# Graph message passing with layer norms and a routed expert feed-forward layer

A Trainium2 kernel in raw Bass, and a series of changes to it. Each change is traced through the code, then its result is given.

The kernel normalises the node rows into xn_d, gathers source rows for groups of edges on GpSimd, and multiplies them with edge features on VectorE into the two pr buffers. For each group TensorE contracts the products with one-hot matrices, turns the result, applies the path selection and places the sums in bank(BM + b), while ScalarE moves data out of PSUM between these steps. A conditional block handles nodes outside the first window through more_item, with semaphore thresholds computed from the loop indices. The messages are added to X, a second layer norm follows, and shared and routed experts run, the routed ones on weight slots held in ring. Every engine has its own program, and explicit semaphores such as part_ok, part_used, ev_ok, tp_ok, evt_ok, put_ok and added_ok order them.

## The inputs

The reference program's inputs, by name, type and shape:

~~~text
x: float32 [625, 512]
src: int32 [20000]
dst: int32 [20000]
edge_attr_512: float32 [20000, 512]
L0_gnn_path_coeffs: float32 [64]
L0_gnn_path_indices: int32 [64, 3]
L0_ffn_Wr: float32 [512, 64]
L0_ffn_sWg: float32 [2, 512, 512]
L0_ffn_sWu: float32 [2, 512, 512]
L0_ffn_sWd: float32 [2, 512, 512]
L0_ffn_Wg: float32 [64, 512, 512]
L0_ffn_Wu: float32 [64, 512, 512]
L0_ffn_Wd: float32 [64, 512, 512]
~~~

## The kernel

This version passes the check below. Parts that the changes do not touch are left out, as marked.

~~~python
import concourse.bass as bass
from concourse import mybir
ALU = mybir.AluOpType
ACT = mybir.ActivationFunctionType
AX = mybir.AxisListType
F32 = mybir.dt.float32
I32 = mybir.dt.int32
U32 = mybir.dt.uint32
RMAX = bass.bass_isa.ReduceOp.max
ds = bass.ds
def gnn_moe(nc, x, src, dst, edge_attr, path_coeffs, path_indices, w_router,
            s_gate, s_up, s_down, w_gate, w_up, w_down, out):
    sync, act, pool, pe, dve = nc.sync, nc.scalar, nc.gpsimd, nc.tensor, nc.vector
    N, D = x.shape
    NE_EDGES = src.shape[0]
    NP_PATHS = path_coeffs.shape[0]
    EXT = 32
    NSEG = D // EXT
    E = w_router.shape[1]
    F = w_gate.shape[2]
    TOPK = 6
    EPS = 1e-5
    P = 128
    BP = 125
    NB = N // BP
    KT = D // P
    FT = F // P
    QW = 4
    CW = 4
    EC = QW * CW
    GE = P * EC
    QE = GE // QW
    NG = -(-NE_EDGES // GE)
    NR = NG * QW
    SHORT = NE_EDGES - (NG - 1) * GE
    FQ, REST = divmod(SHORT, QE)
    EC0 = CW * FQ + 1
    WIN = P // QW
    MAXJ = (N - 1) // WIN
    PPQ = P // EXT
    NFT = NP_PATHS // PPQ
    PARTS = 4
    PP = NP_PATHS // PARTS
    HP = PP // 2
    SUB = 2 * PARTS
    FPP = NFT // PARTS
    TA, TC = 64, 32
    TB = TA + TC
    UG = EXT // FPP
    CAP = -(-N // TB) * TB
    MAXB = CAP // TB
    KA = 5
    YR = 8
    OFF = 8192
    LOW, HIGH = -3e38, 3e38
    MAXC = -(-(E + N * TOPK // TB) // 4) * 4
    TCR = MAXC + 4
    assert UG * PP == P and UG * NSEG == P
    NPAIR = N * TOPK
    LPP = -(-(E * CAP + TB) // P)
# ... lines 61 to 63 left out
    def sb(name, shape, dt=F32):
        return nc.alloc_sbuf_tensor(name, shape, dt)
    ident = sb("ident", [P, P])
    X = sb("X", [BP, NB, D])
    WSZ = 2 * KT * F + FT * D
    GSZ = EC * D
    PSZ = EC * HP * EXT
    R_H = 4 * WSZ
    R_HT = R_H + NB * D
    R_HID = R_HT + KT * N
    R_N = R_HID + 2 * FT * BP
    R_PR = 4 * GSZ
    BIG = R_PR + 2 * PSZ
# ... lines 77 to 81 left out
    def weights_in(mem, o):
        gu = mem[:, o:o + 2 * KT * F].rearrange("p (w k f) -> p w k f", w=2, k=KT)
        d = mem[:, o + 2 * KT * F:o + WSZ].rearrange("p (j d) -> p j d", j=FT)
        return gu, d
    def weights(slot):
        return weights_in(ring, slot * WSZ)
# ... lines 88 to 90 left out
    H = hmem[0:BP, :].rearrange("p (b d) -> p b d", b=NB)
# ... lines 92 to 95 left out
    O_EV = 2 * EC * WIN
    O_PL = O_EV + 3 * D
    O_HID = NB * TOPK * E
# ... lines 99 to 108 left out
    def later(parts, size, dt=F32):
        o = at[0]
        at[0] += size
        assert at[0] <= BIG - R_N
        v = nodes[0:parts, o:o + size]
        return v if dt is F32 else v.bitcast(dt)
# ... lines 115 to 122 left out
    def for_lists(parts, size):
        o = at_list[0]
        at_list[0] += size
        assert at_list[0] <= R_N
        return big[0:parts, o:o + size]
# ... lines 128 to 156 left out
    def until_products(parts, size, dt=F32):
        o = at_tmp[0]
        at_tmp[0] += size
        assert at_tmp[0] <= BIG
        v = big[0:parts, o:o + size]
        return v if dt is F32 else v.bitcast(dt)
# ... lines 163 to 210 left out
    ps = nc.alloc_psum_tensor("ps", [P, 8 * 512], F32)
    def bank(k, n=512):
        return ps[:, 512 * k:512 * k + n]
    xn_d = nc.dram_tensor("xn_d", [N, D], F32).ap()
    h_d = nc.dram_tensor("h_d", [N, D], F32).ap()
    pair_d = nc.dram_tensor("pair_d", [P * LPP, 4], I32).ap()
    y_d = nc.dram_tensor("y_d", [(N + P - BP) * YR, D], F32).ap()
    ct_d = nc.dram_tensor("ct_d", [TCR, 4], I32).ap()
    def sem(name):
        return nc.alloc_semaphore(name)
    def at(t, *of):
        return isinstance(t, int) and t in of
    class Count:
        def __init__(self, eng, name):
            self.eng, self.sem, self.n = eng, sem(name), 0
        def __call__(self, ins):
            self.n += 1
            ins.then_inc(self.sem, 1)
            return self.n
        def own(self):
            self.eng.wait_ge(self.sem, self.n)
    V, A, G, T = Count(dve, "dve_n"), Count(act, "act_n"), Count(pool, "pool_n"), Count(pe, "pe_n")
    def VV(ins):
        V(ins)
        V.own()
    def after(eng, c, n=None):
        eng.wait_ge(c.sem, c.n if n is None else n)
    ticks, pe_ticks = sem("pool_ticks"), sem("pe_ticks")
    def pool_ready():
        pool.sem_inc(ticks, 1)
    def pe_ready():
        pe.sem_inc(pe_ticks, 1)
    def load(eng, name, *pairs, strided=False):
        s = sem(name)
        for o, i in pairs:
            eng.dma_start(o, i, allow_slow_non_contiguous=strided).then_inc(s, 16)
        return s, 16 * len(pairs)
    def rows(pairs_of):
        cut = BP // 16 * 16
        return [pairs_of(slice(0, cut)), pairs_of(slice(cut, BP))]
    e_in = [sem(f"e_in{k}") for k in (0, 1)]
    x_in = [sem(f"x_in{k}") for k in (0, 1)]
    part_ok = sem("part_ok")
    def load_edges(s, first, until=None, quarters=range(QW), short=False):
        for h in quarters:
            if until is not None:
                sync.wait_ge(part_ok, until + 2 * h)
            if short and h == FQ:
                sync.dma_start(es[s][0:REST, CW * FQ, :], edge_attr[FQ * QE:SHORT, :]).then_inc(e_in[s], 16)
            else:
                sync.dma_start(es[s][:, CW * h:CW * (h + 1), :].rearrange("p r d -> p (r d)"),
                               edge_attr[ds(first + QE * h, QE), :].rearrange("(p r) d -> p (r d)", r=CW)
                               ).then_inc(e_in[s], 16)
    PER = 3
    def gather_sources(s, table, c0, until=None, chunks=EC):
        for c in range(chunks):
            if until is not None and c % PER == 0 and (c > 0 or not at(until, 0)):
                pool.wait_ge(part_ok, until + c // PER)
            pool.indirect_dma_start(xs[s][:, c, :], None, xn_d[:, :],
                                    bass.IndirectOffsetOnAxis(ap=table[:, c0 + c:c0 + c + 1], axis=0)
                                    ).then_inc(x_in[s], 16)
    BA_ = 3
    def load_x(name, b0, b1):
        return load(sync, name, *rows(lambda r: (X[r, b0:b1, :], x.rearrange("(b p) d -> p b d", p=BP)[r, b0:b1])))
    x_first, x_last = load_x("ld_x_a", 0, BA_), load_x("ld_x_b", BA_, NB)
    load_edges(0, 0, quarters=range(1))
    g_src = G(pool.memset(src_r[0:QW, :], 0))
    G(pool.memset(ident[:, :], 0.0))
    G(pool.memset(ones[:, :], 1.0))
    G.own()
    G(pool.affine_select(out=ident[:, :], in_=ident[:, :], compare_op=ALU.not_equal, fill=1.0,
                         base=0, pattern=[[-1, P]], channel_multiplier=1))
    G(pool.affine_select(out=tri[:, :], in_=ones[:, :], compare_op=ALU.is_gt, fill=0.0,
                         base=0, pattern=[[1, P]], channel_multiplier=-1))
    G(pool.iota(iotaw[:, :], pattern=[[1, N]], base=0, channel_multiplier=0,
                allow_small_or_imprecise_dtypes=True))
    G(pool.iota(woff[:, :], pattern=[[WIN, MAXJ + 1]], base=0, channel_multiplier=0,
                allow_small_or_imprecise_dtypes=True))
    G(pool.iota(steps[:, :], pattern=[[WIN, MAXJ]], base=WIN, channel_multiplier=0,
                allow_small_or_imprecise_dtypes=True))
    G(pool.iota(gtab[:, :], pattern=[[GE, NG]], base=SHORT - GE, channel_multiplier=0))
    G(pool.memset(es[0][:, CW * FQ, :], 0.0))
    g_rest = G.n
    G(pool.iota(lane_i[:, :], pattern=[[1, 1]], base=0, channel_multiplier=1))
    G(pool.iota(quart_i[:, :], pattern=[[0, P]], base=0, channel_multiplier=1))
    G(pool.iota(quarter[:, :], pattern=[[1, QW], [0, WIN]], base=0, channel_multiplier=0,
                allow_small_or_imprecise_dtypes=True))
    G(pool.affine_select(out=lo_of[:, :], in_=ones[0:NR, 0:NG], compare_op=ALU.is_ge, fill=0.0,
                         base=0, pattern=[[-QW, NG]], channel_multiplier=1))
    G(pool.iota(ioe[:, :], pattern=[[1, E]], base=0, channel_multiplier=0,
                allow_small_or_imprecise_dtypes=True))
    G(pool.iota(tcol[:, :], pattern=[[1, 1]], base=0, channel_multiplier=1,
                allow_small_or_imprecise_dtypes=True))
    G(pool.iota(segi[:, :], pattern=[[-PP, UG], [0, NSEG]], base=P, channel_multiplier=1))
    G(pool.iota(segm[:, :], pattern=[[0, UG], [1, NSEG]], base=1, channel_multiplier=0,
                allow_small_or_imprecise_dtypes=True))
    pay4 = pay[:, :, :]
    G(pool.iota(pay4[:, :, 0].rearrange("p (b k) -> p b k", b=NB), pattern=[[BP, NB], [0, TOPK]],
# ... lines 309 to 324 left out
    def by_lane(r):
        return r[FQ:QW, :].rearrange("g (p r) -> g p r", r=CW)[:, 0:REST, 0]
# ... lines 327 to 329 left out
    def load_ends(name, r, ends):
        return load(act, name,
                    (r[QW:NR, :], ends[SHORT:NE_EDGES].rearrange("(g e) -> g e", e=QE)),
                    (r[0:FQ, :], ends[0:FQ * QE].rearrange("(g e) -> g e", e=QE)),
                    (by_lane(r), ends[FQ * QE:SHORT].rearrange("(g e) -> g e", g=1)), strided=True)
    s_src, n_src = load_ends("ld_src", src_r, src)
    s_dst, n_dst = load_ends("ld_dst", dst_r, dst)
    s_pi, n_pi = load(act, "ld_paths", (praw[:, :], path_indices.rearrange("(a n) c -> a (n c)", a=1)))
    cview = path_coeffs.rearrange("(t q) -> q t", q=PP)
    iview = path_indices.rearrange("(t q) c -> q t c", q=PP)
    pairs = []
    for qq in range(PARTS):
        pairs.append((cof[:, qq:qq + 1], cview[:, qq:qq + 1].unsqueeze(0).broadcast_to([UG, PP, 1])))
        pairs.append((i3i[:, qq:qq + 1], iview[:, qq, 2:3].unsqueeze(0).broadcast_to([UG, PP, 1])))
    s_co, n_co = load(sync, "ld_coef", *pairs, strided=True)
    act.wait_ge(G.sem, 3)
    act.activation(wmax[0:1, 0:1], ones[0:1, 0:1], ACT.Sqrt)
    def layer_norm(dst_of, make_block):
        for b in range(NB):
            make_block(b)
            V(dve.bn_stats(bn6[:, b, :], X[:, b, :]))
        V.own()
        for b in range(NB):
            V(dve.bn_aggr(mv[:, b, :], bn6[:, b, :]))
        V.own()
        var, ve, r0, r1, tmp = mv[:, :, 1], st[:, 0, :], st[:, 1, :], st[:, 2, :], st[:, 3, :]
        VV(dve.tensor_scalar(ve, var, EPS, None, ALU.add))
        after(act, V)
        A(act.activation(r0, ve, ACT.Sqrt))
        after(dve, A)
        VV(dve.reciprocal(r1, r0))
        VV(dve.tensor_tensor(tmp, r1, r1, ALU.mult))
        VV(dve.tensor_tensor(tmp, tmp, ve, ALU.mult))
        VV(dve.tensor_scalar(tmp, tmp, -0.5, 1.5, ALU.mult, ALU.add))
        VV(dve.tensor_tensor(r1, r1, tmp, ALU.mult))
        done = []
        for b in range(NB):
            done.append(V(dve.tensor_scalar(dst_of(b), X[:, b, :], mv[:, b, 0:1], r1[:, b:b + 1],
                                            ALU.subtract, ALU.mult)))
        return done
    def store_rows(eng, name, b0, b1):
        return load(eng, name, *rows(lambda r: (xn_d.rearrange("(b p) d -> p b d", p=BP)[r, b0:b1], xn[r, b0:b1])))
    def x_there(b):
        if b in (0, BA_):
            dve.wait_ge(*(x_last if b else x_first))
    ln1 = layer_norm(lambda b: xn[:, b, :], x_there)
    act.wait_ge(V.sem, ln1[BA_ - 1])
    s_xa, n_xa = store_rows(act, "st_xn_a", 0, BA_)
    sync.wait_ge(V.sem, ln1[NB - 1])
    s_xb, n_xb = store_rows(sync, "st_xn_b", BA_, NB)
    sync.wait_ge(G.sem, g_rest)
    load_edges(0, 0, quarters=range(1, QW), short=True)
    act.wait_ge(s_xa, n_xa)
    s_wr, n_wr = load(act, "ld_router", (wr[:, :, :], w_router.rearrange("(p k) e -> p k e", k=KT)))
    act.wait_ge(G.sem, g_const)
    s_zero, n_zero = load(act, "fill_rows", (y_d[N * YR:, :], es[0][TC:TC + (P - BP) * YR, CW * FQ, :]))
    s_fill, n_fill = load(act, "fill_pairs", (pair_d.rearrange("(p r) c -> p r c", r=LPP), fill[:, :, :]))
    after(dve, G, g_const)
    dve.wait_ge(s_src, n_src)
    VV(dve.tensor_copy(src_q, src_r))
    v_src = V.n
    after(pe, G, g_const)
    after(pe, V, v_src)
    for r in range(CW):
        ins = pe.transpose(bank(0)[:, NR * r:NR * (r + 1)],
                           src_q.rearrange("g (p r) -> g r p", r=CW)[:, r, :], ident[0:NR, 0:NR])
    t_src = T(ins)
    dve.wait_ge(s_dst, n_dst)
# ... lines 398 to 443 left out
    for qq in range(PARTS):
        V(dve.tensor_scalar(sel[:, qq, :], segm[:, :], i3f[:, qq:qq + 1], cof[:, qq:qq + 1],
                            ALU.is_equal, ALU.mult))
    VV(dve.tensor_scalar(half[:, 0:1], tcol[:, :], float(TA), None, ALU.is_ge))
    VV(dve.tensor_scalar(half[:, 1:2], tcol[:, :], float(TC), None, ALU.is_ge))
    VV(dve.scalar_tensor_tensor(half[:, 1:2], tcol[:, :], float(2 * TC), half[:, 1:2], ALU.is_ge, ALU.add))
    VV(dve.scalar_tensor_tensor(half[:, 1:2], tcol[:, :], float(3 * TC), half[:, 1:2], ALU.is_ge, ALU.add))
    for k, m in ((0, 2.0), (1, 4.0)):
        V(dve.tensor_scalar(halfm[:, k:k + 1], half[:, k:k + 1], YR * OFF * m, None, ALU.add))
    for o in (bank(2), bank(7)):
        V(dve.memset(o, 0.0))
    v_sel = V.n
    def rows_stored(eng):
        eng.wait_ge(s_xa, n_xa)
        eng.wait_ge(s_xb, n_xb)
    sync.wait_ge(x_in[0], 16 * EC0)
    sync.wait_ge(s_zero, n_zero)
    load_edges(1, SHORT)
    after(pool, V, v_idx)
    rows_stored(pool)
    gather_sources(0, idx, 0, chunks=EC0)
    for eng in (sync, act, pool, pe, dve):
        eng.wait_ge(V.sem, v_tab)
    nmax = nc.values_load(ntab[0:1, 0:1], min_val=0, max_val=MAXJ)
    part_used = sem("part_used")
    oh_ab, oh_ok = sem("oh_ab"), sem("oh_ok")
    pl_ab, place_ok = sem("pl_ab"), sem("place_ok")
    ev_ok, tp_ok, evt_ok, sel_ok, sum_ok = (sem(n) for n in ("ev_ok", "tp_ok", "evt_ok", "sel_ok", "sum_ok"))
    put_ok = sem("put_ok")
    more_ok, idxx_ok, added_ok = sem("more_ok"), sem("idxx_ok"), sem("added_ok")
    regs = [[dve.alloc_register(f"off{k}_{m}") for m in range(2 * HP)] for k in (0, 1)]
    BA, BS, BM = 0, 2, 3
    def edge_bank(qq):
        return bank(BA + qq % 2)
    def one_hots(t, s, bias, c0=0, c1=EC, chunks=EC):
        if c0 == 0 and not at(t, 0, 1):
            act.wait_ge(part_used, SUB * t - SUB)
        for c in range(c0, min(c1, chunks)):
            ins = act.activation(onehot[s][:, c, :], iotaw[:, 0:WIN], ACT.Abs, bias=bias(c))
        if c1 < chunks:
            return
        ins.then_inc(oh_ab, 1)
        act.wait_ge(oh_ab, t + 1)
        act.activation(onehot[s][:, 0:chunks, :], onehot[s][:, 0:chunks, :], ACT.Relu, scale=-1.0,
                       bias=ones[:, 0:1]).then_inc(oh_ok, 1)
    def place_rows(t, bias):
        if not at(t, 0):
            act.wait_ge(put_ok, NB * t)
        act.activation(place, iotaw[:, :], ACT.Abs, bias=bias).then_inc(pl_ab, 1)
        act.wait_ge(pl_ab, t + 1)
        act.activation(place, place, ACT.Relu, scale=-1.0, bias=ones[:, 0:1]).then_inc(place_ok, 1)
    def products(t, s, edges, sources, chunks=EC):
        for k in range(SUB):
            rg = regs[k % 2]
            dve.load(rg, offs[0:1, 2 * HP * k:2 * HP * (k + 1)])
            if k == 0:
                dve.wait_ge(e_in[s], edges)
                dve.wait_ge(x_in[s], sources)
            if k > 1 or not at(t, 0):
                dve.wait_ge(part_used, SUB * t + k - 1)
            for p in range(HP):
                o1 = dve.snap(rg[2 * p], min_val=0, max_val=D - EXT)
                o2 = dve.snap(rg[2 * p + 1], min_val=0, max_val=D - EXT)
                ins = dve.tensor_tensor(pr[k % 2][:, 0:chunks, EXT * p:EXT * (p + 1)],
                                        xs[s][:, 0:chunks, ds(o1, EXT)], es[s][:, 0:chunks, ds(o2, EXT)], ALU.mult)
                if p == HP - 1:
                    ins.then_inc(part_ok, 1)
                if k <= EC // PER and (p % PER == PER - 1 or p == HP - 1):
                    dve.memset(opening[:, PER * k + p // PER:PER * k + p // PER + 1], 0.0)
    def contract(t, s, k, chunks=EC):
        h0 = HP * EXT * (k % 2)
        pe.wait_ge(part_ok, SUB * t + k + 1)
        if k == 0:
            pe.wait_ge(oh_ok, t + 1)
        if k % 2 == 0 and (k > 2 or not at(t, 0)):
            pe.wait_ge(evt_ok, PARTS * t + k // 2 - 1)
        for r in range(CW):
            for h in range(QW):
                if CW * h + r >= chunks:
                    continue
                ins = pe.matmul(edge_bank(k // 2)[WIN * h:WIN * (h + 1), h0:h0 + HP * EXT],
                                onehot[s][:, CW * h + r, :], pr[k % 2][:, CW * h + r, :], start=r == 0,
                                stop=r == min(CW, chunks - CW * h) - 1)
        ins.then_inc(part_used, 1)
    def evict(t, qq):
        act.wait_ge(part_used, SUB * t + 2 * qq + 2)
        if qq > 0 or not at(t, 0):
            act.wait_ge(tp_ok, PARTS * t + qq)
        act.activation(ev.rearrange("p (u q) -> p u q", q=PP),
                       edge_bank(qq).rearrange("p (q u) -> p u q", q=PP), ACT.Copy).then_inc(ev_ok, 1)
    def turn(t, qq):
        pe.wait_ge(ev_ok, PARTS * t + qq + 1)
        for f in range(FPP):
            ins = pe.transpose(edge_bank(qq)[:, P * f:P * (f + 1)], ev[:, P * f:P * (f + 1)], ident[:, :])
        ins.then_inc(tp_ok, 1)
    def evict_turned(t, qq):
        act.wait_ge(tp_ok, PARTS * t + qq + 1)
        if qq > 0 or not at(t, 0):
            act.wait_ge(sel_ok, PARTS * t + qq)
        act.activation(evT, edge_bank(qq), ACT.Copy).then_inc(evt_ok, 1)
    def select(t, qq):
        pe.wait_ge(evt_ok, PARTS * t + qq + 1)
        if qq == 0 and not at(t, 0):
            pe.wait_ge(sum_ok, t)
        for f in range(FPP):
            ins = pe.matmul(bank(BS)[:, P * f:P * (f + 1)], evT[:, P * f:P * (f + 1)], sel[:, qq, :],
                            start=qq == 0 and f == 0, stop=qq == PARTS - 1 and f == FPP - 1)
        ins.then_inc(sel_ok, 1)
    def evict_sums(t):
        act.wait_ge(sel_ok, PARTS * t + PARTS)
        if not at(t, 0):
            act.wait_ge(put_ok, NB * t)
        act.activation(sums, bank(BS), ACT.Copy).then_inc(sum_ok, 1)
    def put(t, blocks, start=False, stop=False):
        pe.wait_ge(sum_ok, t + 1)
        pe.wait_ge(place_ok, t + 1)
        for b in blocks:
            pe.matmul(bank(BM + b)[0:BP, :], place[:, BP * b:BP * (b + 1)], sums,
                      start=start, stop=stop).then_inc(put_ok, 1)
    def add_block(b):
        xv = X[:, b, :].rearrange("p (i u) -> p i u", u=EXT)
        return dve.tensor_tensor(xv, xv, bank(BM + b)[0:BP, :].rearrange("p (u i) -> p i u", u=EXT), ALU.add)
    after(act, V, v_win)
    after(act, G, g_const)
    one_hots(0, 0, lambda c: wdst[:, c:c + 1], chunks=EC0)
    rows_stored(dve)
    dve.wait_ge(s_fill, n_fill)
    after(dve, V, v_sel)
    after(pe, V, v_sel)
    for t in range(NG):
        s = t % 2
        if 0 < t < NG - 1:
            load_edges(1 - s, SHORT + t * GE, SUB * t)
        if t < NG - 1:
            gather_sources(1 - s, idx, EC * (t + 1), SUB * t)
        chunks = EC if t else EC0
        products(t, s, 16 * QW * (t // 2 + 1), 16 * EC * (t // 2) + 16 * (EC if s else EC0), chunks)
        for k in range(SUB):
            contract(t, s, k, chunks)
            q = PARTS * t + k // 2 - 1
            if q >= 0 and k % 2 == 0:
                turn(q // PARTS, q % PARTS)
                evict_turned(q // PARTS, q % PARTS)
            if q >= 0 and k % 2 == 1:
                select(q // PARTS, q % PARTS)
            if k % 2 == 1:
                evict(t, k // 2)
            if t > 0 and k == 1:
                evict_sums(t - 1)
            if t > 0 and 2 <= k < 2 + NB:
                put(t - 1, range(k - 2, k - 1), start=t == 1)
            if t + 1 < NG and 2 <= k < 6:
                one_hots(t + 1, 1 - s, lambda c: wdst[:, EC * (t + 1) + c:EC * (t + 1) + c + 1],
                         CW * (k - 2), CW * (k - 1))
            if k == SUB - 1:
                place_rows(t, nrow[:, t:t + 1])
    turn(NG - 1, PARTS - 1)
    evict_turned(NG - 1, PARTS - 1)
    select(NG - 1, PARTS - 1)
    evict_sums(NG - 1)
    put(NG - 1, range(NB), stop=True)
    gu_in = [sem(f"gu_in{k}") for k in range(4)]
    d_in = [sem(f"d_in{k}") for k in range(4)]
    def load_shared(e, gu, d):
        return load(sync, f"ld_shared{e}",
                    (gu[:, 0], s_gate[e].rearrange("(p k) f -> p k f", k=KT)),
                    (gu[:, 1], s_up[e].rearrange("(p k) f -> p k f", k=KT)),
                    (d, s_down[e].rearrange("(j p) d -> p j d", p=P)))
    def load_gate_up(e, k):
        gu, d = weights(k)
        for o, i in ((gu[:, 0], w_gate), (gu[:, 1], w_up)):
            sync.dma_start(o, i[ds(e, 1), :, :].rearrange("a (p k) f -> p (a k) f", k=KT)).then_inc(gu_in[k], 16)
    def load_down(e, k):
        gu, d = weights(k)
        sync.dma_start(d.rearrange("p (h m) d -> p h (m d)", m=2),
                       w_down[ds(e, 1), :, :].rearrange("a (h p m) d -> p (a h) (m d)", p=P, m=2)
                       ).then_inc(d_in[k], 16)
    def load_expert(e, k):
        load_gate_up(e, k)
        load_down(e, k)
    for t in range(2):
        sync.wait_ge(part_ok, SUB * (NG - 1) + 3 * t)
        load_gate_up(t, t)
        sync.wait_ge(part_ok, SUB * (NG - 1) + 3 * t + 2)
        load_down(t, t)
    dve.nop().then_inc(added_ok, 1)
    def more_item(j, g, first, chunks):
        x = j * NG + g
        t = x + NG
        c0 = g * EC
        load_edges(1, first, short=chunks < EC)
        pool.wait_ge(part_ok, SUB * t)
        pool_ready()
        pool.tensor_copy(idxx[:, :], idx[:, ds(c0, EC)]).then_inc(idxx_ok, 1)
        pool.wait_ge(idxx_ok, x + 1)
        pool_ready()
        gather_sources(1, idxx, 0, chunks=chunks)
        dve.wait_ge(added_ok, NB * x + NB + 1)
        dve.tensor_scalar(wdx[:, :], wdst[:, ds(c0, EC)], woff[:, ds(j + 1, 1)], None, ALU.add)
        dve.tensor_scalar(nrx[:, :], nrow[:, ds(g, 1)], woff[:, ds(j + 1, 1)], None, ALU.subtract
                          ).then_inc(more_ok, 1)
        products(t, 1, 16 * QW * (NG // 2 + x + 1),
                 16 * EC * (NG // 2) + 16 * EC0 + j * (16 * EC0 + 16 * EC * (NG - 1)) + 16 * EC * g, chunks)
        act.wait_ge(more_ok, x + 1)
        one_hots(t, 1, lambda c: wdx[:, c:c + 1], chunks=chunks)
        place_rows(t, nrx[:, :])
        for qq in range(PARTS):
            contract(t, 1, 2 * qq, chunks)
            contract(t, 1, 2 * qq + 1, chunks)
            evict(t, qq)
            turn(t, qq)
            evict_turned(t, qq)
            select(t, qq)
        evict_sums(t)
        pe.wait_ge(added_ok, NB * x + NB + 1)
        put(t, range(NB), start=True, stop=True)
        dve.wait_ge(put_ok, NB * t + NB)
        for b in range(NB):
            add_block(b).then_inc(added_ok, 1)
    none_left = sem("none_left")
    with nc.If(nmax > 0):
        dve.wait_ge(put_ok, NB * NG)
        for b in range(NB):
            add_block(b).then_inc(added_ok, 1)
        with nc.Fori(0, nmax) as j:
            sync.wait_ge(part_ok, SUB * (j * NG + NG))
            more_item(j, 0, 0, EC0)
            with nc.Fori(1, NG) as g:
                first = sync.value_load(gtab[0:1, ds(g, 1)], min_val=0, max_val=NE_EDGES - GE)
                sync.wait_ge(part_ok, SUB * (j * NG + g + NG))
                more_item(j, g, first, EC)
        for b in range(NB):
            dve.memset(bank(BM + b), 0.0).then_inc(none_left, 1)
        dve.wait_ge(none_left, NB)
    nparts = nmax * (NG * SUB) + NG * SUB
    y_out = [sem(f"y_out{s}") for s in range(4)]
    pool.wait_ge(s_fill, n_fill)
    for s in range(4):
        for k in (0, 1):
            pool.dma_start(none[s][k:k + 1, :], src[0:4].unsqueeze(0)).then_inc(y_out[s], 16)
    sync.wait_ge(part_used, nparts)
    shw = [load_shared(0, *shared)]
    load_expert(2, 2)
    def add_messages(b):
        dve.wait_ge(put_ok, NB * (NG - 1) + b + 1)
        VV(add_block(b))
    ln2 = layer_norm(lambda b: H[:, b, :], add_messages)
# ... lines 691 to 696 left out
    BC, BEU, BT, BEG, BH, BY = 2, 3, 4, 5, 6, 7
    QF = E // 4
# ... lines 699 to 728 left out
    UPS = 8
    v_spread = {}
    UP = [(w, j, k) for w in (0, 1) for j in range(FT) for k in range(KT)]
    def shared_up_part(u, og, ou, n0, n1):
        b = u % NB
        for w, j, k in UP[n0:n1]:
            ins = pe.matmul(bank((og, ou)[w])[:, BP * j:BP * (j + 1)], shared[0][:, w, k, P * j:P * (j + 1)],
                            hT[:, k, BP * b:BP * (b + 1)], start=k == 0, stop=k == KT - 1)
        if n1 == len(UP):
            ins.then_inc(ge_ok, 1)
    def shared_up(u, og, ou, lag=1):
        if u % NB == 0:
            pe.wait_ge(*shw[u // NB])
        if u in v_spread:
            after(pe, V, v_spread[u])
        pe.wait_ge(he_ok, u + lag)
        shared_up_part(u, og, ou, 0, len(UP))
    def shared_hidden(u, og, ou):
        if u == 0:
            act.wait_ge(s_h, n_h)
        act.wait_ge(ge_ok, u + 1)
        act.wait_ge(he_ok, u + 1)
        act.activation(sg_e, bank(og)[:, 0:FT * BP], ACT.Silu).then_inc(se_ok, 1)
        dve.wait_ge(se_ok, u + 1)
        dve.wait_ge(de_ok, u + 1)
        dve.tensor_tensor(hids, sg_e, bank(ou)[:, 0:FT * BP], ALU.mult).then_inc(he_ok, 1)
    def shared_down(u, o, stop=True):
        pe.wait_ge(he_ok, u + 2)
        pe.wait_ge(ye_ok, u + 1 if o == BEG else u)
        for j in range(FT):
            ins = pe.matmul(bank(o)[0:BP, :], hids[:, BP * j:BP * (j + 1)], shared[1][:, j, :],
                            start=j == 0, stop=stop and j == FT - 1)
        ins.then_inc(de_ok, 1)
    def shared_add(u, o):
        b = u % NB
        dve.wait_ge(de_ok, u + 2)
        dve.wait_ge(ye_ok, u + 1)
        if u == 0:
            after(dve, A, a_x)
        dve.tensor_tensor(X[:, b, :], X[:, b, :], bank(o)[0:BP, :], ALU.add).then_inc(ye_ok, 1)
    def keep_clock(n):
        for _ in range(n):
            pe.matmul(bank(BC), weights(0)[0][:, 0, 0, 0:P], weights(0)[0][:, 0, 0, :], start=True, stop=True)
    def route(b):
        after(pe, A, a_ht[b])
        if b > 2:
            after(pe, A, a_lg[b - 3])
        for k in range(KT):
            ins = pe.matmul(lg[b], hT[:, k, BP * b:BP * (b + 1)], wr[:, k, :], start=k == 0, stop=k == KT - 1)
        T(ins)
        after(act, T)
        A(act.activation(lgs[:, b, 0:E], lg[b], ACT.Copy))
        a_lg.append(A.n)
# ... lines 782 to 784 left out
    act.activation(wmax[0:1, 0:1], ones[0:1, 0:1], ACT.Exp)
    pe.wait_ge(s_wr, n_wr)
    pe.wait_ge(gu_in[0], 32)
    keep_clock(4)
# ... lines 789 to 857 left out
    C = 1 + 2 * TOPK
    def mark(e):
        if e >= 2:
            after(dve, T, t_list[e - 2])
        V(dve.tensor_tensor(oneh[e % 2], iotaw[0:BP, 1:1 + TB].unsqueeze(1).broadcast_to([BP, NB, TB]),
                            rkm[:, :, e:e + 1].broadcast_to([BP, NB, TB]), ALU.is_equal))
        v_mark[e] = V.n
    def pick(e, o):
        after(pe, V, v_mark[e])
        for b in range(NB):
            ins = pe.matmul(o, oneh[e % 2][:, b, :], vals[:, b, :], start=b == 0, stop=b == NB - 1)
        t_list[e] = T(ins)
    FILL = (7, 10, 14, 17, 19)
# ... lines 871 to 900 left out
    def sums_of(k):
        if k >= 2:
            dve.wait_ge(en_ok, k - 1)
        VV(dve.tensor_tensor(hot, idxf[:, :, k:k + 1].broadcast_to([BP, NB, E]),
                             ioe[0:BP, :].unsqueeze(1).broadcast_to([BP, NB, E]), ALU.is_equal))
        VV(dve.tensor_tensor(lgs[:, :, 0:E], hot, rk, ALU.mult))
        V(dve.tensor_tensor(entry[k % 2][:, :, 0, :], hot, codes[:, :, k:k + 1].broadcast_to([BP, NB, E]), ALU.mult))
        V(dve.tensor_tensor(entry[k % 2][:, :, 1, :], hot, vals[:, :, 1 + k:2 + k].broadcast_to([BP, NB, E]), ALU.mult))
        VV(dve.tensor_reduce(desf3[:, :, k], lgs[:, :, 0:E], axis=AX.X, op=ALU.add))
        VV(dve.scalar_tensor_tensor(rank6[:, :, k], idxf[:, :, k], -float(CAP), desf3[:, :, k], ALU.mult, ALU.add))
    def ranks(k):
        VV(dve.tensor_tensor(oneh[k % 2], iotaw[0:BP, 0:TB].unsqueeze(1).broadcast_to([BP, NB, TB]),
                             rank6[:, :, k:k + 1].broadcast_to([BP, NB, TB]), ALU.is_equal))
        v_entry[k] = V.n
    def entries(k):
        sums_of(k)
        ranks(k)
    def enter(k):
        after(pe, V, v_entry[k])
        for b in range(NB):
            ins = pe.matmul(table, oneh[k % 2][:, b, :], entry[k % 2][:, b].rearrange("p w e -> p (w e)"),
                            start=k == 0 and b == 0, stop=k == TOPK - 1 and b == NB - 1)
        ins.then_inc(en_ok, 1)
    def take_table():
        dve.wait_ge(en_ok, TOPK)
        V(dve.tensor_copy(two, table.rearrange("p (w e) -> p w e", w=2)))
        VV(dve.tensor_scalar(idx_1[:, KA:E], table[:, KA:E], float(YR * OFF), None, ALU.add))
        VV(dve.tensor_single_scalar(idx_1[:, KA:E], idx_1[:, KA:E], 3, op=ALU.logical_shift_right))
        return V.n
    def early_pairs(e0, e1):
# ... lines 931 to 941 left out
        return V.n
    def spread(ready, e0, e1, of):
        n = e1 - e0
        o = bank(BEU)
# ... lines 946 to 959 left out
    def pairs_out(first, end):
        for m in range(first, end):
            pool.indirect_dma_start(pair_d[:, :], bass.IndirectOffsetOnAxis(ap=desi[:, m:m + 1], axis=0),
                                    pay[:, m, :], None).then_inc(s_pair, 16)
    def has_more(eng, t):
        flag = mrow[0:1, t:t + 1] if isinstance(t, int) else crow[0:1, ds(4 * t + 2, 1)]
        return eng.value_load(flag, min_val=0, max_val=1) > 0
    def gather(s, t, at_):
        def rows_of(n):
            if isinstance(t, int):
                row = idx_1[0:n, t:t + 1]
            else:
                row = gi[s][0:n, 0:1]
            pool.indirect_dma_start(xg[s][0:n], None, h_d[:, :],
                                    bass.IndirectOffsetOnAxis(ap=row, axis=0),
                                    bounds_check=N - 1, oob_is_err=False).then_inc(g_in[s], 16)
# ... lines 976 to 998 left out
        load_down(t, t % 4)
        if t == 38:
            sync.wait_ge(de_ok, NB + 1)
            shw.append(load_shared(1, *shared))
    def transpose_rows(t, s, gathered):
        k2 = s % 2
        pe.wait_ge(g_in[s], gathered)
        pe.wait_ge(xt_ok, t + 2)
        for k in range(KT):
            ins = pe.transpose(bank(BT)[:, TB * k:TB * (k + 1)],
                               xg[s].rearrange("p (q k) -> p k q", k=KT)[:, k, :], ident[0:TB, 0:TB])
        ins.then_inc(tr_ok, 1)
        act.wait_ge(tr_ok, t + 1)
        act.wait_ge(gu_ok, t + 1)
        act.activation(xgT[k2], bank(BT)[:, 0:KT * TB].rearrange("p (k n) -> p k n", k=KT),
                       ACT.Copy).then_inc(xt_ok, 1)
    def scatter(t, s, at_):
        more = has_more(pool, t)
        pool.wait_ge(y_ok, t + 2)
        pool_ready()
        def row_of(k):
            return sia[:, k, t:t + 1] if isinstance(t, int) else si[s][:, k:k + 1]
        def rows_out(k, w):
            pool.indirect_dma_start(y_d.rearrange("r (h d) -> (r h) d", d=w),
                                    bass.IndirectOffsetOnAxis(ap=row_of(k), axis=0),
                                    yb[s][:, k * D // 2:k * D // 2 + w], None,
                                    bounds_check=N * YR * D // w - 1, oob_is_err=False
                                    ).then_inc(y_out[s], 16)
# ... lines 1027 to 1031 left out
    def gate_up_item(t, s, loads):
# ... lines 1033 to 1043 left out
        W = F // 4
# ... lines 1045 to 1052 left out
        W = F // 2
# ... lines 1054 to 1060 left out
        act.wait_ge(hd_ok, t + 1)
        act.activation(sg[k2][:, 0:2 * P], bank(k2)[:, 0:2 * P], ACT.Silu)
        act.activation(sg[k2][:, 2 * P:3 * P], bank(BC)[:, 0:P], ACT.Silu).then_inc(sg_ok, 1)
        dve.wait_ge(sg_ok, t + 1)
        dve.wait_ge(ht_ok, t + 1)
        dve.tensor_tensor(hid[k2][:, 0:2 * P], sg[k2][:, 0:2 * P], bank(k2)[:, 2 * P:4 * P], ALU.mult)
        dve.tensor_tensor(hid[k2][:, 2 * P:3 * P], sg[k2][:, 2 * P:3 * P], bank(BC)[:, P:2 * P],
                          ALU.mult).then_inc(hd_ok, 1)
    def transpose_hidden(t, s):
        k2 = s % 2
        pe.wait_ge(hd_ok, t + 3)
        pe.wait_ge(hc_ok, t + 1)
        pe.transpose(bank(BH)[:, 2 * P:3 * P], hid[k2][:, 2 * P:3 * P], ident[:, :])
        for m in range(2):
            ins = pe.transpose(bank(BH)[:, P * m:P * (m + 1)],
                               hid[k2][:, 0:2 * P].rearrange("p (c m) -> p m c", m=2)[:, m, :], ident[:, :])
        ins.then_inc(ht_ok, 1)
        act.wait_ge(ht_ok, t + 3)
        act.wait_ge(dn_ok, t + 3)
        act.activation(hTs[k2][:, :], bank(BH)[:, 0:3 * P], ACT.Copy).then_inc(hc_ok, 1)
    def down(t, s, at_, used, loaded):
        k2 = s % 2
        gu, d = weights(s)
        more = has_more(pe, t)
        pe.wait_ge(hc_ok, t + 2)
        pe.wait_ge(y_ok, t + 1)
        pe.wait_ge(d_in[s], loaded)
        W = D // 4
# ... lines 1089 to 1095 left out
        W = D // 2
# ... lines 1097 to 1102 left out
        W = D // 4
# ... lines 1104 to 1113 left out
    def first_items(i):
        transpose_rows(4 * i, 0, 16 * i + 16)
        if at(i, 0):
            shared_up_part(0, BEU, 1, FILL[KA - 1], FILL[KA - 1] + 1)
            list_products(KA - 1, KA)
            pool.wait_ge(tr_ok, 1)
            after(pool, V, v_idx[KA - 1])
            gather(0, KA - 1, KA - 1)
# ... lines 1122 to 1136 left out
    def quad(i, left, at_=None, up=None, dn=None):
        for s in range(4):
            t = 4 * i + s
            a = t if at_ is None else at_ + s
            if s + 6 < left and not at(t, 0, 1, 2):
                pool.wait_ge(tr_ok, t + 3)
                gather((s + 2) % 4, t + 6, t + 6)
            if s + 1 < left:
# ... lines 1145 to 1177 left out
            if at(t, 1, 2):
                for n in (5, 6, 7) if at(t, 1) else (8,):
                    pool.wait_ge(tr_ok, n - 3)
                    gather(n % 4, n, n)
            if at(t, 0, KA):
# ... lines 1183 to 1202 left out
    O = Count(dve, "ov_n")
    def OO(ins):
        O(ins)
        O.own()
    with nc.If(nquad > QF):
# ... lines 1208 to 1243 left out
        with nc.Fori(QF, nquad) as i:
            o = 4 * (i - QF)
            sync.wait_ge(y_ok, 4 * i + 1)
            for s in range(4):
# ... lines 1248 to 1250 left out
                sync.wait_ge(g_in[s], 16 * i)
                sync.dma_start(Lg[:, ds(o + s, 1), :], pair_d[ds(row, TB), :].unsqueeze(1)).then_inc(ov_in, 16)
                for h in range(P // TA):
                    sync.dma_start(Ls[TA * h:TA * (h + 1), 0, ds(o + s, 1), :],
                                   pair_d[ds(row, TA), :].unsqueeze(1)).then_inc(ov_in, 16)
                for h in range(P // TC):
                    sync.dma_start(Ls[TC * h:TC * (h + 1), 1, ds(o + s, 1), :],
                                   pair_d[ds(row + TA, TC), :].unsqueeze(1)).then_inc(ov_in, 16)
            n_ov = 64 * (1 + P // TA + P // TC)
            dve.wait_ge(ov_in, n_ov * (i - QF) + n_ov)
            pool.wait_ge(ov_in, n_ov * (i - QF) + n_ov)
            pool.wait_ge(tr_ok, 4 * i)
            for s in range(4):
                gather(s, 4 * i + s, o + s)
# ... lines 1265 to 1273 left out
    def rows_of_block(b):
        return y_d[BP * b * YR:(BP * b + P) * YR, :].rearrange("(p k) d -> p k d", k=YR)
    ov = out.rearrange("(b p) d -> p b d", p=BP)
    tot = ring[0:BP, 3 * WSZ:3 * WSZ + NB * D].rearrange("p (b d) -> p b d", b=NB)
    def read_rows(b, k):
        return load(sync, f"ld_y{b}_{k}", (yall[:, b, k:k + 3], rows_of_block(b)[:, k:k + 3]))
    yl = [[read_rows(b, k) for k in (0, 3)] for b in range(NB)]
    outs = []
    def sum_rows(b):
        for y in yl[b]:
            dve.wait_ge(*y)
        VV(dve.tensor_tensor(yall[0:BP, b, 0:3], yall[0:BP, b, 0:3], yall[0:BP, b, 3:6], ALU.add))
        VV(dve.tensor_tensor(tot[:, b, :], yall[0:BP, b, 0], yall[0:BP, b, 1], ALU.add))
        VV(dve.tensor_tensor(tot[:, b, :], tot[:, b, :], yall[0:BP, b, 2], ALU.add))
    def sum_three(b):
        dve.wait_ge(*yl[b][1])
        VV(dve.tensor_tensor(tot[:, b, :], yall[0:BP, b, 3], yall[0:BP, b, 4], ALU.add))
        VV(dve.tensor_tensor(tot[:, b, :], tot[:, b, :], yall[0:BP, b, 5], ALU.add))
        VV(dve.tensor_tensor(X[:, b, :], X[:, b, :], tot[:, b, :], ALU.add))
    three_ok = sem("three_ok")
    def three_rows(b, o):
        pe.wait_ge(*yl[b][0])
        for k in range(3):
            ins = pe.matmul(bank(o)[0:BP, :], ident[0:BP, 0:BP], yall[0:BP, b, k], start=False, stop=k == 2)
        ins.then_inc(three_ok, 1)
    def store(b):
        after(sync, V)
        outs.append(load(sync, f"st_out{b}", *rows(lambda r: (ov[r, b], X[r, b, :]))))
    def finish(b):
        dve.wait_ge(ye_ok, NB + 2 + b)
        VV(dve.tensor_tensor(X[:, b, :], X[:, b, :], tot[:, b, :], ALU.add))
        store(b)
    def add_down(b, o):
        dve.wait_ge(three_ok, b - (NB - 3))
        VV(dve.tensor_tensor(X[:, b, :], X[:, b, :], bank(o)[0:BP, :], ALU.add))
        store(b)
# ... lines 1310 to 1329 left out
_INS = ["x", "src", "dst", "edge_attr_512", "L0_gnn_path_coeffs", "L0_gnn_path_indices", "L0_ffn_Wr",
        "L0_ffn_sWg", "L0_ffn_sWu", "L0_ffn_sWd", "L0_ffn_Wg", "L0_ffn_Wu", "L0_ffn_Wd"]
def kernel(**inputs):
# ... lines 1333 to 1338 left out
    for name in _INS:
        a = _np.ascontiguousarray(inputs[name])
        arrays[f"in_{name}"] = a
        args.append(nc.dram_tensor(f"in_{name}", a.shape, _mybir.dt.from_np(a.dtype), kind="ExternalInput").ap())
    args.append(nc.dram_tensor("out_0", inputs["x"].shape, F32, kind="ExternalOutput").ap())
# ... lines 1344 to 1347 left out
~~~

## The check

Each version is built for the chip and then run in the instruction-level simulator with its race detector on. The run must end, and the outputs must be finite and agree with the reference within bounds. A version can fail by a data race (a PSUM bank conflict among them), a semaphore race, a deadlock, NaN or inf, wrong values, a read of memory that it has not written, or a refusal by the build. The simulator fills memory that was never written with NaN and refuses most reads of bytes that still belong to an earlier tile.

## Change 1, to the kernel above

This one passes the check and is taken as given; some later changes start from it.

~~~diff
--- before.py
+++ after.py
@@ -218,8 +218,6 @@
     ct_d = nc.dram_tensor("ct_d", [TCR, 4], I32).ap()
     def sem(name):
         return nc.alloc_semaphore(name)
-    def at(t, *of):
-        return isinstance(t, int) and t in of
     class Count:
         def __init__(self, eng, name):
             self.eng, self.sem, self.n = eng, sem(name), 0
@@ -250,7 +248,6 @@
         return [pairs_of(slice(0, cut)), pairs_of(slice(cut, BP))]
     e_in = [sem(f"e_in{k}") for k in (0, 1)]
     x_in = [sem(f"x_in{k}") for k in (0, 1)]
-    part_ok = sem("part_ok")
     def load_edges(s, first, until=None, quarters=range(QW), short=False):
         for h in quarters:
             if until is not None:
@@ -264,16 +261,12 @@
     PER = 3
     def gather_sources(s, table, c0, until=None, chunks=EC):
         for c in range(chunks):
-            if until is not None and c % PER == 0 and (c > 0 or not at(until, 0)):
+            if until is not None and c % PER == 0:
                 pool.wait_ge(part_ok, until + c // PER)
             pool.indirect_dma_start(xs[s][:, c, :], None, xn_d[:, :],
                                     bass.IndirectOffsetOnAxis(ap=table[:, c0 + c:c0 + c + 1], axis=0)
                                     ).then_inc(x_in[s], 16)
-    BA_ = 3
-    def load_x(name, b0, b1):
-        return load(sync, name, *rows(lambda r: (X[r, b0:b1, :], x.rearrange("(b p) d -> p b d", p=BP)[r, b0:b1])))
-    x_first, x_last = load_x("ld_x_a", 0, BA_), load_x("ld_x_b", BA_, NB)
-    load_edges(0, 0, quarters=range(1))
+    s_x, n_x = load(sync, "ld_x", *rows(lambda r: (X[r, :, :], x.rearrange("(b p) d -> p b d", p=BP)[r])))
     g_src = G(pool.memset(src_r[0:QW, :], 0))
     G(pool.memset(ident[:, :], 0.0))
     G(pool.memset(ones[:, :], 1.0))
@@ -290,7 +283,6 @@
                 allow_small_or_imprecise_dtypes=True))
     G(pool.iota(gtab[:, :], pattern=[[GE, NG]], base=SHORT - GE, channel_multiplier=0))
     G(pool.memset(es[0][:, CW * FQ, :], 0.0))
-    g_rest = G.n
     G(pool.iota(lane_i[:, :], pattern=[[1, 1]], base=0, channel_multiplier=1))
     G(pool.iota(quart_i[:, :], pattern=[[0, P]], base=0, channel_multiplier=1))
     G(pool.iota(quarter[:, :], pattern=[[1, QW], [0, WIN]], base=0, channel_multiplier=0,
@@ -342,11 +334,14 @@
         pairs.append((cof[:, qq:qq + 1], cview[:, qq:qq + 1].unsqueeze(0).broadcast_to([UG, PP, 1])))
         pairs.append((i3i[:, qq:qq + 1], iview[:, qq, 2:3].unsqueeze(0).broadcast_to([UG, PP, 1])))
     s_co, n_co = load(sync, "ld_coef", *pairs, strided=True)
-    act.wait_ge(G.sem, 3)
-    act.activation(wmax[0:1, 0:1], ones[0:1, 0:1], ACT.Sqrt)
-    def layer_norm(dst_of, make_block):
+    s_wr, n_wr = load(act, "ld_router", (wr[:, :, :], w_router.rearrange("(p k) e -> p k e", k=KT)))
+    act.wait_ge(G.sem, g_const)
+    s_zero, n_zero = load(act, "fill_rows", (y_d[N * YR:, :], es[0][TC:TC + (P - BP) * YR, CW * FQ, :]))
+    s_fill, n_fill = load(act, "fill_pairs", (pair_d.rearrange("(p r) c -> p r c", r=LPP), fill[:, :, :]))
+    def layer_norm(dst_of, make_block=None):
         for b in range(NB):
-            make_block(b)
+            if make_block:
+                make_block(b)
             V(dve.bn_stats(bn6[:, b, :], X[:, b, :]))
         V.own()
         for b in range(NB):
@@ -367,23 +362,17 @@
             done.append(V(dve.tensor_scalar(dst_of(b), X[:, b, :], mv[:, b, 0:1], r1[:, b:b + 1],
                                             ALU.subtract, ALU.mult)))
         return done
+    sync.wait_ge(s_x, n_x)
+    sync.wait_ge(G.sem, g_const)
+    load_edges(0, 0, quarters=range(2), short=True)
     def store_rows(eng, name, b0, b1):
         return load(eng, name, *rows(lambda r: (xn_d.rearrange("(b p) d -> p b d", p=BP)[r, b0:b1], xn[r, b0:b1])))
-    def x_there(b):
-        if b in (0, BA_):
-            dve.wait_ge(*(x_last if b else x_first))
-    ln1 = layer_norm(lambda b: xn[:, b, :], x_there)
-    act.wait_ge(V.sem, ln1[BA_ - 1])
-    s_xa, n_xa = store_rows(act, "st_xn_a", 0, BA_)
+    dve.wait_ge(s_x, n_x)
+    ln1 = layer_norm(lambda b: xn[:, b, :])
+    act.wait_ge(V.sem, ln1[2])
+    s_xa, n_xa = store_rows(act, "st_xn_a", 0, 3)
     sync.wait_ge(V.sem, ln1[NB - 1])
-    s_xb, n_xb = store_rows(sync, "st_xn_b", BA_, NB)
-    sync.wait_ge(G.sem, g_rest)
-    load_edges(0, 0, quarters=range(1, QW), short=True)
-    act.wait_ge(s_xa, n_xa)
-    s_wr, n_wr = load(act, "ld_router", (wr[:, :, :], w_router.rearrange("(p k) e -> p k e", k=KT)))
-    act.wait_ge(G.sem, g_const)
-    s_zero, n_zero = load(act, "fill_rows", (y_d[N * YR:, :], es[0][TC:TC + (P - BP) * YR, CW * FQ, :]))
-    s_fill, n_fill = load(act, "fill_pairs", (pair_d.rearrange("(p r) c -> p r c", r=LPP), fill[:, :, :]))
+    s_xb, n_xb = store_rows(sync, "st_xn_b", 3, NB)
     after(dve, G, g_const)
     dve.wait_ge(s_src, n_src)
     VV(dve.tensor_copy(src_q, src_r))
@@ -456,15 +445,19 @@
     def rows_stored(eng):
         eng.wait_ge(s_xa, n_xa)
         eng.wait_ge(s_xb, n_xb)
+    rows_stored(sync)
+    load_edges(0, 0, quarters=range(2, QW), short=True)
     sync.wait_ge(x_in[0], 16 * EC0)
     sync.wait_ge(s_zero, n_zero)
     load_edges(1, SHORT)
     after(pool, V, v_idx)
     rows_stored(pool)
     gather_sources(0, idx, 0, chunks=EC0)
+    gather_sources(1, idx, EC)
     for eng in (sync, act, pool, pe, dve):
         eng.wait_ge(V.sem, v_tab)
     nmax = nc.values_load(ntab[0:1, 0:1], min_val=0, max_val=MAXJ)
+    part_ok = sem("part_ok")
     part_used = sem("part_used")
     oh_ab, oh_ok = sem("oh_ab"), sem("oh_ok")
     pl_ab, place_ok = sem("pl_ab"), sem("place_ok")
@@ -475,6 +468,8 @@
     BA, BS, BM = 0, 2, 3
     def edge_bank(qq):
         return bank(BA + qq % 2)
+    def at(t, *of):
+        return isinstance(t, int) and t in of
     def one_hots(t, s, bias, c0=0, c1=EC, chunks=EC):
         if c0 == 0 and not at(t, 0, 1):
             act.wait_ge(part_used, SUB * t - SUB)
@@ -574,7 +569,6 @@
         s = t % 2
         if 0 < t < NG - 1:
             load_edges(1 - s, SHORT + t * GE, SUB * t)
-        if t < NG - 1:
             gather_sources(1 - s, idx, EC * (t + 1), SUB * t)
         chunks = EC if t else EC0
         products(t, s, 16 * QW * (t // 2 + 1), 16 * EC * (t // 2) + 16 * (EC if s else EC0), chunks)
@@ -638,7 +632,6 @@
         pool.wait_ge(idxx_ok, x + 1)
         pool_ready()
         gather_sources(1, idxx, 0, chunks=chunks)
-        dve.wait_ge(added_ok, NB * x + NB + 1)
         dve.tensor_scalar(wdx[:, :], wdst[:, ds(c0, EC)], woff[:, ds(j + 1, 1)], None, ALU.add)
         dve.tensor_scalar(nrx[:, :], nrow[:, ds(g, 1)], woff[:, ds(j + 1, 1)], None, ALU.subtract
                           ).then_inc(more_ok, 1)
~~~

## Change 2, on top of change 1

~~~diff
--- before.py
+++ after.py
@@ -465,9 +465,7 @@
     put_ok = sem("put_ok")
     more_ok, idxx_ok, added_ok = sem("more_ok"), sem("idxx_ok"), sem("added_ok")
     regs = [[dve.alloc_register(f"off{k}_{m}") for m in range(2 * HP)] for k in (0, 1)]
-    BA, BS, BM = 0, 2, 3
-    def edge_bank(qq):
-        return bank(BA + qq % 2)
+    BA, BT_, BS, BM = 0, 1, 2, 3
     def at(t, *of):
         return isinstance(t, int) and t in of
     def one_hots(t, s, bias, c0=0, c1=EC, chunks=EC):
@@ -510,32 +508,36 @@
         pe.wait_ge(part_ok, SUB * t + k + 1)
         if k == 0:
             pe.wait_ge(oh_ok, t + 1)
-        if k % 2 == 0 and (k > 2 or not at(t, 0)):
-            pe.wait_ge(evt_ok, PARTS * t + k // 2 - 1)
+        if k > 1 or not at(t, 0):
+            pe.wait_ge(ev_ok, SUB * t + k - 1)
         for r in range(CW):
             for h in range(QW):
                 if CW * h + r >= chunks:
                     continue
-                ins = pe.matmul(edge_bank(k // 2)[WIN * h:WIN * (h + 1), h0:h0 + HP * EXT],
-                                onehot[s][:, CW * h + r, :], pr[k % 2][:, CW * h + r, :], start=r == 0,
+                ins = pe.matmul(bank(BA)[WIN * h:WIN * (h + 1), h0:h0 + HP * EXT], onehot[s][:, CW * h + r, :],
+                                pr[k % 2][:, CW * h + r, :], start=r == 0,
                                 stop=r == min(CW, chunks - CW * h) - 1)
         ins.then_inc(part_used, 1)
-    def evict(t, qq):
-        act.wait_ge(part_used, SUB * t + 2 * qq + 2)
+    def evict(t, k):
+        h0 = HP * EXT * (k % 2)
+        act.wait_ge(part_used, SUB * t + k + 1)
+        if k > 1 or not at(t, 0):
+            act.wait_ge(tp_ok, PARTS * t + k // 2)
+        act.activation(ev.rearrange("p (u q) -> p u q", q=PP)[:, :, HP * (k % 2):HP * (k % 2 + 1)],
+                       bank(BA)[:, h0:h0 + HP * EXT].rearrange("p (q u) -> p u q", q=HP),
+                       ACT.Copy).then_inc(ev_ok, 1)
+    def turn(t, qq):
+        pe.wait_ge(ev_ok, SUB * t + 2 * qq + 2)
         if qq > 0 or not at(t, 0):
-            act.wait_ge(tp_ok, PARTS * t + qq)
-        act.activation(ev.rearrange("p (u q) -> p u q", q=PP),
-                       edge_bank(qq).rearrange("p (q u) -> p u q", q=PP), ACT.Copy).then_inc(ev_ok, 1)
-    def turn(t, qq):
-        pe.wait_ge(ev_ok, PARTS * t + qq + 1)
+            pe.wait_ge(evt_ok, PARTS * t + qq)
         for f in range(FPP):
-            ins = pe.transpose(edge_bank(qq)[:, P * f:P * (f + 1)], ev[:, P * f:P * (f + 1)], ident[:, :])
+            ins = pe.transpose(bank(BT_)[:, P * f:P * (f + 1)], ev[:, P * f:P * (f + 1)], ident[:, :])
         ins.then_inc(tp_ok, 1)
     def evict_turned(t, qq):
         act.wait_ge(tp_ok, PARTS * t + qq + 1)
         if qq > 0 or not at(t, 0):
             act.wait_ge(sel_ok, PARTS * t + qq)
-        act.activation(evT, edge_bank(qq), ACT.Copy).then_inc(evt_ok, 1)
+        act.activation(evT, bank(BT_), ACT.Copy).then_inc(evt_ok, 1)
     def select(t, qq):
         pe.wait_ge(evt_ok, PARTS * t + qq + 1)
         if qq == 0 and not at(t, 0):
@@ -580,8 +582,7 @@
                 evict_turned(q // PARTS, q % PARTS)
             if q >= 0 and k % 2 == 1:
                 select(q // PARTS, q % PARTS)
-            if k % 2 == 1:
-                evict(t, k // 2)
+            evict(t, k)
             if t > 0 and k == 1:
                 evict_sums(t - 1)
             if t > 0 and 2 <= k < 2 + NB:
@@ -632,6 +633,7 @@
         pool.wait_ge(idxx_ok, x + 1)
         pool_ready()
         gather_sources(1, idxx, 0, chunks=chunks)
+        dve.wait_ge(added_ok, NB * x + NB + 1)
         dve.tensor_scalar(wdx[:, :], wdst[:, ds(c0, EC)], woff[:, ds(j + 1, 1)], None, ALU.add)
         dve.tensor_scalar(nrx[:, :], nrow[:, ds(g, 1)], woff[:, ds(j + 1, 1)], None, ALU.subtract
                           ).then_inc(more_ok, 1)
@@ -643,7 +645,8 @@
         for qq in range(PARTS):
             contract(t, 1, 2 * qq, chunks)
             contract(t, 1, 2 * qq + 1, chunks)
-            evict(t, qq)
+            evict(t, 2 * qq)
+            evict(t, 2 * qq + 1)
             turn(t, qq)
             evict_turned(t, qq)
             select(t, qq)
~~~

The change accumulates all edge products in bank(BA), evicts each half separately, turns into bank(BT_), and restores dve's added_ok wait in more_item. Two things are to be checked: whether contract rewrites a half of bank(BA) only after its evict, leaving the other half's sums intact, and whether the ev_ok, tp_ok and evt_ok thresholds match the increments in both the group loop and more_item.

With `D` = 512, `NSEG` and `PP` are 16 and `HP * EXT` is 256, so even `k` fills columns 0-255 and odd `k` columns 256-511 of bank 0. `contract(0, 0)` raises `part_used` to 1, and `evict(0, 0)` then reads the lower half on all 128 partitions. For `contract(0, 1)` the guard `if k > 1 or not at(t, 0):` is false, so pe waits only for `part_ok` 2, which dve raises. For larger `k` the wait `SUB * t + k - 1` covers `evict(t, k - 2)`, not `evict(t, k - 1)`. A half is therefore rewritten only after its evict, but the write at `h` = 0, partitions 0-31, is unordered with act's read of the other half.

The counts agree: eight `ev_ok`, four `tp_ok` and four `evt_ok` per group or item. They guard bytes, not the bank.

The Trainium skill's page "PSUM — Partial Sum Buffer" states that two engines on one bank and quadrant collide even at disjoint columns, without arbitration. The read can return wrong data on a chip, and the pair is a data race.

Verdict: it fails with a data race.

Result: the version failed with a data race.

~~~text
PsumBankConflict: PSUM bank conflict (core 0): PE WRITE(ps) and the earlier Activation READ(ps) both use PSUM bank 0, partitions 0-31, and nothing orders them: the earlier instruction is Activation instruction #28 and engine PE is only synchronized with Activation instructions through #27. Two engines may not access one 2048-byte PSUM bank within the same 32-partition quadrant at the same time, reads included and whether or not their bytes overlap (here partitions 0-127 on Activation and 0-31 on PE): the bank is one single-ported RAM per partition and the hardware does not arbitrate. On trn2 the NEFF runs to completion and NRT reports TRAINIUM_NC_ERROR_TYPE_PSUM_COLLISION (NRT_EXEC_COMPLETED_WITH_ERR, code 1004), a colliding read can return corrupted data and a colliding Activation or DVE write is mostly dropped; measured for every pairing of a PE write, an Activation read or write and a DVE read or write in one block, clean across quadrants and across banks. Order the two with a semaphore wait, or put them on different banks. (neuron-cc's scheduler fences such pairs, in a pass concourse does not run; Tile serializes the accesses to each PSUM bank.)
[cut]
~~~

## Change 3, on top of change 1

~~~diff
--- before.py
+++ after.py
@@ -632,6 +632,7 @@
         pool.wait_ge(idxx_ok, x + 1)
         pool_ready()
         gather_sources(1, idxx, 0, chunks=chunks)
+        dve.wait_ge(added_ok, NB * x + NB + 1)
         dve.tensor_scalar(wdx[:, :], wdst[:, ds(c0, EC)], woff[:, ds(j + 1, 1)], None, ALU.add)
         dve.tensor_scalar(nrx[:, :], nrow[:, ds(g, 1)], woff[:, ds(j + 1, 1)], None, ALU.subtract
                           ).then_inc(more_ok, 1)
@@ -653,11 +654,13 @@
         dve.wait_ge(put_ok, NB * t + NB)
         for b in range(NB):
             add_block(b).then_inc(added_ok, 1)
+        dve.wait_ge(added_ok, NB * x + 2 * NB + 1)
     none_left = sem("none_left")
     with nc.If(nmax > 0):
         dve.wait_ge(put_ok, NB * NG)
         for b in range(NB):
             add_block(b).then_inc(added_ok, 1)
+        dve.wait_ge(added_ok, NB + 1)
         with nc.Fori(0, nmax) as j:
             sync.wait_ge(part_ok, SUB * (j * NG + NG))
             more_item(j, 0, 0, EC0)
~~~

The change adds three dve waits on added_ok: before wdx is written in more_item, at the end of more_item, and before the Fori over j. Two things are to be checked: whether the count NB * x + 2 * NB + 1 is reached by increments already issued when an item ends, and whether the nop and the first NB add_block calls bring added_ok to NB + 1 before the loop.

`x = j * NG + g` runs through 0, 1, 2 and on without a gap, because each `j` calls `more_item` for `g` from 0 to `NG - 1`. An item ends with `NB` calls of `add_block(b).then_inc(added_ok, 1)`. With 1 from `dve.nop()` and `NB` from the first round, dve has issued 1 + NB + NB * (x + 1) increments by then, which is `NB * x + 2 * NB + 1`. That is 2 * NB + 1 at item 0 and 3 * NB + 1 at item 1. The additions already stand behind the passed wait `put_ok` `NB * t + NB`, so they finish without another engine, and the wait ends.

`dve.nop().then_inc(added_ok, 1)` stands outside `nc.If(nmax > 0)` and always runs. Each of the `NG` groups issues `NB` puts, so `dve.wait_ge(put_ok, NB * NG)` is met. The `NB` additions after it bring `added_ok` to `NB + 1`.

The wait before `wdx` asks for `NB * x + NB + 1`, exactly what dve issued before item `x`. Each new wait counts only dve's own earlier work, so none closes a circle.

Verdict: it passes the check.

Result: the version passed the check.

## Change 4, on top of change 3

~~~diff
--- before.py
+++ after.py
@@ -660,7 +660,6 @@
         dve.wait_ge(put_ok, NB * NG)
         for b in range(NB):
             add_block(b).then_inc(added_ok, 1)
-        dve.wait_ge(added_ok, NB + 1)
         with nc.Fori(0, nmax) as j:
             sync.wait_ge(part_ok, SUB * (j * NG + NG))
             more_item(j, 0, 0, EC0)
~~~

The change removes dve's wait for added_ok to reach NB + 1 between the first add_block calls and the Fori over j. Two things are to be checked: whether the wait inside more_item at x equal to 0 orders those first updates of X before the next ones, and whether put overwrites bank(BM + b) only after the first add_block calls have read it.

At `x` = 0 `more_item` has `dve.wait_ge(added_ok, NB * x + NB + 1)`, which is `NB + 1`, ahead of the writes of `wdx` and `nrx`. `dve.nop()` gives 1 and the first round of `add_block` gives `NB`, all issued earlier on dve. The item's lines in front of this wait belong to sync and pool. The item's own `add_block` calls stand after it in dve's program, so every first update of X is complete before a second one reads X.

`put(t, range(NB), start=True, stop=True)` is the step that overwrites `bank(BM + b)`, from bank 3 upward. In front of it stands `pe.wait_ge(added_ok, NB * x + NB + 1)`, again `NB + 1` at `x` = 0. That count includes all `NB` first additions, whose increments come with their completion, so their reads have ended. Earlier in the item pe writes only banks 0 and 1 through `edge_bank` and bank 2 through `select`.

The first additions need only `put_ok` `NB * NG`, raised by puts that pe issues before the block. Nothing waits in a circle.

Verdict: it passes the check.

Result: the version passed the check.
